# A change to a kernel

A Trainium2 kernel in Tile for eight cores. Each change is traced through the code before it is run; then its result is given, and at the end why.

## The inputs

From the reference program:

~~~python
kernel_name = 'mk_seq_postln_d2_jaxref_r4_4c2688'
~~~

The reference program's inputs, by name, type and shape, before any split over the cores:

~~~text
L0_attn_x: bfloat16 [2, 1024, 512]
L0_attn_Wk: bfloat16 [512, 512]
L0_attn_Wv: bfloat16 [512, 512]
L0_attn_Wr: bfloat16 [512, 512]
L0_attn_Wo: bfloat16 [512, 512]
L0_attn_time_decay: bfloat16 [16, 32]
L0_attn_time_first: bfloat16 [16, 32]
L0_ffn_SU_ug: bfloat16 [512]
L0_ffn_SU_dp: bfloat16 [2048]
L0_ffn_Wscale_ug: bfloat16 [4096]
L0_ffn_Wscale_dp: bfloat16 [512]
L0_ffn_W_up: bfloat16 [2048, 512]
L0_ffn_W_gate: bfloat16 [2048, 512]
L0_ffn_W_down: bfloat16 [512, 2048]
L1_attn_qkv_w: bfloat16 [1536, 512]
L1_attn_qkv_b: bfloat16 [1536]
L1_attn_out_w: bfloat16 [512, 512]
L1_attn_out_b: bfloat16 [512]
L1_ffn_router_w: bfloat16 [8, 512]
L1_ffn_shared_gate: bfloat16 [352, 512]
L1_ffn_shared_up: bfloat16 [352, 512]
L1_ffn_shared_down: bfloat16 [512, 352]
L1_ffn_w_gate: bfloat16 [8, 352, 512]
L1_ffn_w_up: bfloat16 [8, 352, 512]
L1_ffn_w_down: bfloat16 [8, 512, 352]
~~~

## The kernel

This version passes the check below.

~~~python
import math
import ml_dtypes
import numpy as np
import concourse.bass as bass
from concourse import mybir
ALL = ("core_a", "core_b", "hbm")
GRP = [list(range(8))]
F32 = mybir.dt.float32
BF = mybir.dt.bfloat16
ACT = mybir.ActivationFunctionType
ALU = mybir.AluOpType
AX = mybir.AxisListType
BFNP = ml_dtypes.bfloat16
def input_shard_spec():
    quad = ("core_b", "hbm")
    return {
        "L0_attn_x": ("core_a", None, None),
        "L0_attn_Wk": (quad, None),
        "L0_attn_Wv": (quad, None),
        "L0_attn_Wr": (quad, None),
        "L0_attn_Wo": (ALL, None),
        "L0_attn_time_decay": (quad, None),
        "L0_attn_time_first": (quad, None),
        "L0_ffn_W_up": (ALL, None),
        "L0_ffn_W_gate": (ALL, None),
        "L0_ffn_W_down": (ALL, None),
        "L0_ffn_Wscale_dp": (ALL,),
        "L1_attn_out_w": (ALL, None),
        "L1_ffn_shared_gate": (ALL, None),
        "L1_ffn_shared_up": (ALL, None),
        "L1_ffn_shared_down": (ALL, None),
        "L1_ffn_w_gate": (ALL, None, None),
        "L1_ffn_w_up": (ALL, None, None),
        "L1_ffn_w_down": (None, ALL, None),
    }
REGION = {"early": 0, "moe": 0, "ffn": 78336, "late": 78336, "ext": 135680, "msg": 135680}
ORDERED = {mybir.EngineType.PE, mybir.EngineType.Activation, mybir.EngineType.DVE}
def _hadamard(n):
    h = np.ones((1, 1), np.float32)
    while h.shape[0] < n:
        h = np.block([[h, h], [h, -h]])
    return h
def _rope_table():
    freqs = np.arange(0, 32, 2, dtype=np.float32) / np.float32(32)
    ang = np.arange(1024, dtype=np.float32)[:, None] * freqs[None, :]
    emb = np.concatenate([np.sin(ang), np.cos(ang)], axis=-1).astype(np.float32)
    return np.ascontiguousarray(np.tile(emb.T, (4, 1)))
def kernel(tc, ins, outs):
    nc = tc.nc
    out = outs[0]
    pid = nc.partition_id()
    h128 = _hadamard(128)
    tri = (np.arange(128)[None, :] >= np.arange(128)[:, None]).astype(np.float32)
    c_const = nc.inline_tensor(
        np.concatenate([np.eye(128, dtype=np.float32), h128, -h128, tri], axis=1).astype(BFNP), name="c_const"
    )
    c_rope = nc.inline_tensor(_rope_table(), name="c_rope")
    sel = np.zeros((9, 8, 396), np.float32)
    for e in range(8):
        sel[e, e, :352] = 0.5
    sel[8, :, 352:] = 0.5
    c_sel = nc.inline_tensor(sel.reshape(9, 3168).astype(BFNP), name="c_sel")
    with (
        tc.sbuf_pool(name="sb", bufs=1) as sb,
        tc.sbuf_pool(name="ov", bufs=1) as ov_pool,
    ):
        def T(shape, dt=BF, name=None):
            return sb.tile(shape, dt, name=name)
        cursor = {}
        def O_(region, shape, dt=BF, name=None, at=None):
            size = int(np.prod(shape[1:])) * (4 if dt == F32 else 2)
            size = (size + 31) // 32 * 32
            base = REGION[region] + (cursor.get(region, 0) if at is None else at)
            if at is None:
                cursor[region] = cursor.get(region, 0) + size
            return ov_pool.tile(shape, dt, name=name, offset=base)
        chain = []
        def bcast(dst, src, pattern, form):
            with tc.collective(replica_groups=GRP, shared_outs=[dst], sems=1, stream=len(chain)) as cc:
                (recv,) = cc.sems
                inc = cc.remote_dma_broadcast_einops(dst, src, remote_sem=recv, **{form: pattern})
                cc.wait_inc(recv, inc, acquire=[dst])
                trig = cc.last_trigger
            if chain:
                tc.add_manual_dep(
                    trig.ins,
                    chain[-1].ins.name,
                    mybir.DependencyInfo(mybir.DependencyClass.NoSync, mybir.DependencyReason.DATA),
                    reason="exchange order",
                )
            chain.append(trig)
        ld = nc.sync.dma_start
        idle = T([128, 512], BF, "idle")
        nc.vector.memset(idle[:], 0.0)
        tdff = T([128, 4], F32, "tdff")
        nc.vector.memset(tdff[:], 0.0)
        nc.scalar.activation(tdff[:, 3:4], tdff[:, 3:4], ACT.Exp)
        consts = T([128, 512], BF, "consts")
        ld(out=consts[:], in_=c_const[:, :])
        ident = consts[:, 0:128]
        had = consts[:, 128:384].rearrange("p (a b) -> p a b", a=2)
        tri_t = consts[:, 384:512]
        wkvr = O_("early", [128, 3, 512], BF, "wkvr")
        ld(out=wkvr[:, 0, :], in_=ins["L0_attn_Wk"][:, :])
        x_at = cursor["early"]
        x = O_("early", [128, 8, 512], BF, "x")
        xv = ins["L0_attn_x"][0].rearrange("(n p) h -> p n h", p=128)
        for n in range(2):
            ld(out=x[:, 2 * n : 2 * n + 2, :], in_=xv[:, 2 * n : 2 * n + 2, :])
        tdf = T([128, 2], BF, "tdf")
        ld(out=tdf[:, 0:1], in_=ins["L0_attn_time_decay"].rearrange("h (s o) -> (h s) o", o=1))
        ld(out=tdf[:, 1:2], in_=ins["L0_attn_time_first"].rearrange("h (s o) -> (h s) o", o=1))
        ld(out=wkvr[:, 1, :], in_=ins["L0_attn_Wv"][:, :])
        ld(out=wkvr[:, 2, :], in_=ins["L0_attn_Wr"][:, :])
        for n in range(2, 4):
            ld(out=x[:, 2 * n : 2 * n + 2, :], in_=xv[:, 2 * n : 2 * n + 2, :])
        wo_r = O_("early", [64, 512], BF, "wo_r")
        ld(out=wo_r[:], in_=ins["L0_attn_Wo"][:, :])
        gu_r = O_("early", [128, 2, 2, 512], BF, "gu_r")
        for g, k in enumerate(("L0_ffn_W_gate", "L0_ffn_W_up")):
            ld(out=gu_r[:, g, :, :], in_=ins[k].rearrange("(a p) h -> p a h", p=128))
        wd_r = O_("early", [64, 2048], BF, "wd_r")
        ld(out=wd_r[:], in_=ins["L0_ffn_W_down"][:, :])
        moe_r = O_("ffn", [88, 2, 4, 512], BF, "moe_r", at=48 * 1024)
        moe_h = O_("ext", [44, 2, 512], BF, "moe_h")
        for g, (wk, sk) in enumerate((("L1_ffn_w_gate", "L1_ffn_shared_gate"), ("L1_ffn_w_up", "L1_ffn_shared_up"))):
            ld(out=moe_r[:, g, :, :], in_=ins[wk][0].rearrange("(a p) h -> p a h", p=88))
            ld(out=moe_h[:, g, :], in_=ins[sk][:, :])
        qkv_r = O_("ext", [64, 3, 512], BF, "qkv_r")
        ld(
            out=qkv_r[:],
            in_=ins["L1_attn_qkv_w"].rearrange("(a p) h -> p a h", p=512)[bass.ds(pid * 64, 64), :, :],
        )
        md_r = O_("ext", [64, 8, 396], BF, "md_r")
        ld(out=md_r[:, :, 0:352], in_=ins["L1_ffn_w_down"].rearrange("e h i -> h e i"))
        ld(out=md_r[:, :, 352:396], in_=ins["L1_ffn_shared_down"].rearrange("h (e i) -> h e i", e=8))
        vecs = T([52, 128], BF, "vecs")
        ld(out=vecs[48:52, :], in_=ins["L0_ffn_SU_ug"].rearrange("(n p) -> n p", p=128))
        ld(out=vecs[0:32, :], in_=ins["L0_ffn_Wscale_ug"].rearrange("(n p) -> n p", p=128))
        ld(out=vecs[32:48, :], in_=ins["L0_ffn_SU_dp"].rearrange("(n p) -> n p", p=128))
        wsdp = T([64, 1], BF, "wsdp")
        ld(out=wsdp[:], in_=ins["L0_ffn_Wscale_dp"].rearrange("(n o) -> n o", o=1))
        ow_r = O_("ext", [64, 512], BF, "ow_r")
        ld(out=ow_r[:], in_=ins["L1_attn_out_w"][:, :])
        rt_r = T([8, 512], BF, "rt_r")
        ld(out=rt_r[:], in_=ins["L1_ffn_router_w"][:, :])
        xres = O_("early", [128, 2, 512], BF, "xres")
        ld(
            out=xres[:], in_=ins["L0_attn_x"][0, bass.ds((pid % 4) * 256, 256), :].rearrange("(t p) h -> p t h", p=128)
        )
        rope = T([128, 256], F32, "rope")
        ld(out=rope[:], in_=c_rope[:, bass.ds((pid % 4) * 256, 256)])
        rows = T([1, 1024], BF, "rows")
        ld(out=rows[:, 0:512], in_=ins["L1_attn_qkv_b"][1024:1536].rearrange("(o n) -> o n", o=1))
        ld(out=rows[:, 512:1024], in_=ins["L1_attn_out_b"].rearrange("(o n) -> o n", o=1))
        brow = T([1, 8, 2, 64], BF, "brow")
        for a in range(2):
            ld(
                out=brow[:, :, a, :],
                in_=ins["L1_attn_qkv_b"][a * 512 : a * 512 + 512].rearrange("(o s d) -> o s d", o=1, s=8),
            )
        ones = T([128, 128], BF, "ones")
        nc.gpsimd.memset(ones[:], 1.0)
        eps5 = T([128, 1], F32, "eps5")
        nc.gpsimd.memset(eps5[:], 1e-5)
        eps6 = T([128, 1], F32, "eps6")
        nc.gpsimd.memset(eps6[:], 1e-6)
        with tc.manual_schedule(engines=ORDERED), tc.psum_pool(name="psA", bufs=1) as psA:
            def bank(dt=F32, name="bk"):
                if dt == F32:
                    return psA.tile([128, 512], F32, name=name, tag="bk", bufs=8)
                return psA.tile([128, 1024], BF, name=name, tag="bk", bufs=8)
            def V_(out, in_):
                nc.vector.tensor_copy(out, in_)
            def A_(out, in_):
                nc.scalar.copy(out, in_)
            def keep_busy(dst, n):
                for _ in range(n):
                    nc.tensor.matmul(dst, idle[:, 0:128], idle[:], start=True, stop=True)
            keep_busy(bank(F32, "warm")[:], 7)
            wT = O_("early", [128, 3, 4, 128], BF, "wT")
            xT = O_("early", [128, 4, 1024], BF, "xT")
            rw = O_("early", [128, 2, 4, 256], BF, "rw")
            wt_s = O_("early", [128, 1024], F32, "wt_s")
            wv_s = O_("early", [128, 1024], F32, "wv_s")
            den = O_("early", [128, 1024], F32, "den")
            num = O_("early", [128, 1024], F32, "num")
            th = O_("early", [128, 1024], BF, "th")
            gu_s = O_("early", [128, 2, 2, 4, 128], BF, "gu_s")
            def prep_w(n, cp):
                pt = bank(BF, "ptw")
                for k in range(4):
                    nc.tensor.transpose(pt[:, k * 128 : (k + 1) * 128], wkvr[:, n, k * 128 : (k + 1) * 128], ident)
                cp(wT[:, n].rearrange("p k o -> p (k o)"), pt[:, 0:512])
            def prep_x(n0, cp):
                pt = bank(BF, "ptx")
                for j in range(2):
                    for k in range(4):
                        nc.tensor.transpose(
                            pt[:, (k * 2 + j) * 128 : (k * 2 + j + 1) * 128],
                            x[:, n0 + j, k * 128 : (k + 1) * 128],
                            ident,
                        )
                cp(xT[:, :, n0 * 128 : n0 * 128 + 256], pt[:].rearrange("p (k j) -> p k j", k=4))
            e10 = float(np.exp(np.float32(10.0)))
            em10 = float(np.exp(np.float32(-10.0)))
            rv = rw[:, 0].rearrange("p q f -> p (q f)")
            rv2 = rw[:, 1].rearrange("p q f -> p (q f)")
            def proj(half, n):
                sl = slice(half * 512, half * 512 + 512)
                pk = bank(F32, f"p{n}")
                for k in range(4):
                    nc.tensor.matmul(pk[:], wT[:, n, k, :], xT[:, k, sl], start=(k == 0), stop=(k == 3))
                if n == 0:
                    nc.scalar.activation(wt_s[:, sl], pk[:], ACT.Exp)
                if n == 2:
                    nc.scalar.activation(th[:, sl], pk[:], ACT.Tanh, scale=0.5)
                return pk
            def mix(half, pv):
                mixa(half, pv)
                mixb(half)
            def mixa(half, pv):
                sl = slice(half * 512, half * 512 + 512)
                nc.vector.tensor_scalar(wt_s[:, sl], wt_s[:, sl], em10, e10, ALU.max, ALU.min)
                if half == 0:
                    nc.vector.tensor_scalar(wt_s[:, 0:1], wt_s[:, 0:1], tdff[:, 1:2], None, ALU.mult)
                nc.vector.tensor_tensor(wv_s[:, sl], wt_s[:, sl], pv[:], ALU.mult)
            def mixb(half):
                sl = slice(half * 512, half * 512 + 512)
                dec = tdff[:, 0:1].to_broadcast([128, 512])
                i0 = 0.0 if half == 0 else den[:, 511:512]
                i1 = 0.0 if half == 0 else num[:, 511:512]
                nc.vector.tensor_tensor_scan(den[:, sl], dec, wt_s[:, sl], i0, ALU.mult, ALU.add)
                nc.vector.tensor_tensor_scan(num[:, sl], dec, wv_s[:, sl], i1, ALU.mult, ALU.add)
            def inv(half):
                sl = slice(half * 512, half * 512 + 512)
                nc.scalar.activation(wt_s[:, sl], den[:, sl], ACT.Ln, bias=eps6[:])
                nc.scalar.activation(wt_s[:, sl], wt_s[:, sl], ACT.Exp, scale=-1.0)
            def gated(half):
                sl = slice(half * 512, half * 512 + 512)
                nc.vector.tensor_tensor(wv_s[:, sl], num[:, sl], wt_s[:, sl], ALU.mult)
                nc.vector.scalar_tensor_tensor(rv[:, sl], th[:, sl], 1.0, wv_s[:, sl], ALU.add, ALU.mult)
                nc.vector.tensor_copy(rv2[:, sl], rv[:, sl])
            prep_w(0, V_)
            prep_x(0, V_)
            nc.scalar.activation(tdff[:, 2:3], tdf[:, 0:1], ACT.Exp)
            nc.scalar.activation(tdff[:, 0:1], tdff[:, 2:3], ACT.Exp, scale=-1.0)
            nc.scalar.activation(tdff[:, 1:2], tdf[:, 1:2], ACT.Exp)
            prep_x(2, A_)
            prep_w(1, V_)
            prep_w(2, V_)
            prep_x(4, V_)
            prep_x(6, A_)
            proj(0, 0)
            pv0 = proj(0, 1)
            proj(0, 2)
            mix(0, pv0)
            h4 = _hadamard(4)
            def gu_t(k, cp):
                pt = bank(BF, "ptgu")
                for g in range(2):
                    for hf in range(2):
                        c0 = (g * 2 + hf) * 128
                        nc.tensor.transpose(pt[:, c0 : c0 + 128], gu_r[:, g, hf, k * 128 : (k + 1) * 128], ident)
                cp(
                    gu_s[:, :, :, k, :].rearrange("p h g i -> p g h i"),
                    pt[:, 0:512].rearrange("p (g h i) -> p g h i", g=2, h=2),
                )
            proj(1, 0)
            wo_s = O_("early", [128, 4, 64], BF, "wo_s")
            pt = bank(BF, "ptwo")
            for k in range(4):
                nc.tensor.transpose(pt[:, k * 64 : (k + 1) * 64], wo_r[:, k * 128 : (k + 1) * 128], ident[0:64, 0:64])
            nc.scalar.activation(wo_s[:].rearrange("p k o -> p (k o)"), pt[:, 0:256], ACT.Copy, scale=0.5)
            WO = O_("early", [128, 8, 256], BF, "WO")
            bcast(WO[:], wo_s[:].rearrange("p k o -> p (k o)"), "R p f -> S p R f", "repeat")
            pv1 = proj(1, 1)
            gu_t(0, A_)
            gu_t(1, A_)
            mixa(1, pv1)
            gu_t(2, V_)
            gu_t(3, V_)
            proj(1, 2)
            nc.scalar.preload_act_table_set("natural_log_exp_and_others")
            inv(0)
            wsf = T([64, 1], F32, "wsf")
            nc.vector.tensor_scalar(wsf[:], wsdp[:], 1.0 / math.sqrt(2048.0), None, ALU.mult)
            diag = T([64, 64], F32, "diag")
            nc.vector.tensor_scalar(diag[:], ident[0:64, 0:64], wsf[:, 0:1], None, ALU.mult)
            onesf = T([64, 128], F32, "onesf")
            nc.gpsimd.memset(onesf[:], 1.0)
            mixb(1)
            gated(0)
            inv(1)
            gated(1)
            RWD = O_("early", [128, 8, 256], BF, "RWD")
            bcast(RWD[:], rw[:].rearrange("p a q f -> p (a q) f"), "R p S f -> S p R f", "rearrange")
            GU = [O_("ffn", [128, 8, 1024], BF, f"GU{hf}") for hf in range(2)]
            for hf in range(2):
                bcast(GU[hf][:], gu_s[:, hf].rearrange("p g k i -> p (g k i)"), "R p f -> S p R f", "repeat")
            ptv = bank(BF, "ptv")
            nc.tensor.transpose(ptv[:, 0:52], vecs[0:52, :], ident[0:52, 0:52])
            vT = T([128, 52], F32, "vT")
            su_ug = T([128, 4], F32, "su_ug")
            rtT = T([128, 4, 8], BF, "rtT")
            for k in range(4):
                nc.tensor.transpose(ptv[:, 64 + k * 8 : 72 + k * 8], rt_r[:, k * 128 : (k + 1) * 128], ident[0:8, 0:8])
            ptwd = bank(BF, "ptwd")
            for j in range(16):
                nc.tensor.transpose(ptwd[:, j * 64 : (j + 1) * 64], wd_r[:, j * 128 : (j + 1) * 128], ident[0:64, 0:64])
            ptq = bank(BF, "ptq")
            for k in range(4):
                for a in range(3):
                    c0 = k * 192 + a * 64
                    nc.tensor.transpose(ptq[:, c0 : c0 + 64], qkv_r[:, a, k * 128 : (k + 1) * 128], ident[0:64, 0:64])
                c0 = 768 + k * 64
                nc.tensor.transpose(ptq[:, c0 : c0 + 64], ow_r[:, k * 128 : (k + 1) * 128], ident[0:64, 0:64])
            ptm = {}
            for g in range(2):
                for kk in range(2):
                    pt = bank(BF, "ptm")
                    for k2 in range(2):
                        ks = slice((kk * 2 + k2) * 128, (kk * 2 + k2 + 1) * 128)
                        for a in range(4):
                            c0 = k2 * 400 + a * 88
                            nc.tensor.transpose(pt[:, c0 : c0 + 88], moe_r[:, g, a, ks], ident[0:88, 0:88])
                        c0 = k2 * 400 + 352
                        nc.tensor.transpose(pt[:, c0 : c0 + 44], moe_h[:, g, ks], ident[0:44, 0:44])
                    ptm[g, kk] = pt
            mdf = md_r[:].rearrange("p e i -> p (e i)")
            ptmd = []
            for part in range(2):
                pt = bank(BF, "ptmd")
                for j in range(16 if part == 0 else 9):
                    b = part * 16 + j
                    w = min(128, 3168 - b * 128)
                    nc.tensor.transpose(pt[0:w, j * 64 : (j + 1) * 64], mdf[:, b * 128 : b * 128 + w], ident[0:64, 0:64])
                ptmd.append(pt)
            A_(vT[:], ptv[:, 0:52])
            A_(su_ug[:], ptv[:, 48:52])
            A_(rtT[:].rearrange("p k e -> p (k e)"), ptv[:, 64:96])
            wdT = O_("early", [128, 1024], BF, "wdT")
            A_(wdT[:], ptwd[:])
            pb = bank(F32, "pb")
            nc.tensor.matmul(pb[:, 0:64], onesf[:], diag[:], start=True, stop=True)
            wsB = T([128, 64], F32, "wsB")
            A_(wsB[:], pb[:, 0:64])
            qkv_s = T([128, 4, 192], BF, "qkv_s")
            ow_s = T([128, 4, 64], BF, "ow_s")
            A_(qkv_s[:].rearrange("p k i -> p (k i)"), ptq[:, 0:768])
            A_(ow_s[:].rearrange("p k o -> p (k o)"), ptq[:, 768:1024])
            mg_s = [T([128, 4, 396], BF, f"mg_s{g}") for g in range(2)]
            for g in range(2):
                for kk in range(2):
                    (A_, V_)[kk](
                        mg_s[g][:, 2 * kk : 2 * kk + 2, :],
                        ptm[g, kk][:, 0:800].rearrange("p (k i) -> p k i", k=2)[:, :, 0:396],
                    )
            keep_busy(bank(F32, "warm")[:], 5)
            wdv = wdT[:].rearrange("p (ah f) -> p ah f", ah=4)
            bt0 = O_("early", [128, 16, 64], F32, "bt0", at=x_at)
            bt1 = O_("early", [128, 16, 64], F32, "bt1", at=x_at + 4096)
            for ap in range(2):
                pd = bank(F32, "pd")
                for u in range(2):
                    for a2 in range(4):
                        s = 0 if h4[ap * 2 + u, a2] > 0 else 1
                        nc.tensor.matmul(
                            pd[:, u * 256 : (u + 1) * 256], had[:, s, :], wdv[:, a2, :], start=(a2 == 0), stop=(a2 == 3)
                        )
                nc.vector.tensor_tensor(
                    bt0[:, ap * 8 : ap * 8 + 8, :],
                    pd[:].rearrange("p (j o) -> p j o", o=64),
                    wsB[:].unsqueeze(1).to_broadcast([128, 8, 64]),
                    ALU.mult,
                )
            md_s = T([128, 25, 64], BF, "md_s")
            nc.gpsimd.memset(md_s[:, 24, :], 0.0)
            A_(md_s[:, 0:16, :].rearrange("p b o -> p (b o)"), ptmd[0][:])
            A_(md_s[:, 16:24, :].rearrange("p b o -> p (b o)"), ptmd[1][:, 0:512])
            A_(md_s[0:96, 24, :], ptmd[1][0:96, 512:576])
            wd_s = O_("early", [128, 16, 64], BF, "wd_s")
            def wd_stage(s, cur, nxt):
                d = 1 << s
                cv = cur[:].rearrange("p (n two d) o -> p n two d o", two=2, d=d)
                nv = nxt[:].rearrange("p (n two d) o -> p n two d o", two=2, d=d)
                nc.vector.tensor_tensor(nv[:, :, 0], cv[:, :, 0], cv[:, :, 1], ALU.add)
                nc.gpsimd.tensor_tensor(nv[:, :, 1], cv[:, :, 0], cv[:, :, 1], ALU.subtract)
            wd_stage(0, bt0, bt1)
            wd_stage(1, bt1, wd_s)
            wsu = T([128, 16], F32, "wsu")
            nc.vector.tensor_tensor(wsu[:], vT[:, 0:16], vT[:, 32:48], ALU.mult)
        with tc.manual_schedule(engines=ORDERED), tc.psum_pool(name="psB", bufs=1, reuse_waits="tile") as ps:
            def big(name="big"):
                return ps.tile([128, 2, 512], F32, name=name, tag="big", bufs=2)
            def sm(dt=F32, name="sm"):
                if dt == F32:
                    return ps.tile([128, 512], F32, name=name, tag="sm", bufs=2)
                return ps.tile([128, 1024], BF, name=name, tag="sm", bufs=2)
            def accum(t, name):
                return ps.tile([128, 512], F32, name=name, tag=f"acc{t}", bufs=1)
            def ln_stats(pre):
                st = sb.tile([128, 6], F32, name="lnst", tag="lnst", bufs=2)
                mv = sb.tile([128, 8], F32, name="lnmv", tag="lnmv", bufs=2)
                nc.vector.bn_stats(st[:], pre)
                nc.vector.bn_aggr(mv[:, 0:2], st[:])
                return mv
            def rstd_dve(mv):
                v, y0, a, y1 = mv[:, 4:5], mv[:, 5:6], mv[:, 6:7], mv[:, 7:8]
                nc.vector.tensor_scalar(v, mv[:, 1:2], 1e-5, 256.0, ALU.add, ALU.mult)
                nc.vector.tensor_scalar(
                    y0.bitcast(mybir.dt.int32), v.bitcast(mybir.dt.int32), -0.5, float(0x5F3759DF), ALU.mult, ALU.add
                )
                nc.vector.scalar_tensor_tensor(a, y0, v, y0, ALU.mult, ALU.mult)
                nc.vector.scalar_tensor_tensor(y1, a, 3.0, y0, ALU.subtract, ALU.mult)
                nc.vector.scalar_tensor_tensor(a, y1, v, y1, ALU.mult, ALU.mult)
                nc.vector.scalar_tensor_tensor(mv[:, 2:3], a, 12.0, y1, ALU.subtract, ALU.mult)
            def rstd_act(mv):
                nc.scalar.activation(mv[:, 4:5], mv[:, 1:2], ACT.Ln, bias=eps5[:])
                nc.scalar.activation(mv[:, 2:3], mv[:, 4:5], ACT.Exp, scale=-0.5)
            def ln_apply(mv, pre, dst_bf):
                nc.vector.tensor_scalar(dst_bf, pre, mv[:, 0:1], mv[:, 2:3], ALU.subtract, ALU.mult)
            def ln_f32(mv, pre, dst_f32):
                nc.vector.scalar_tensor_tensor(mv[:, 3:4], mv[:, 0:1], -1.0, mv[:, 2:3], ALU.mult, ALU.mult)
                nc.scalar.activation(dst_f32, pre, ACT.Identity, bias=mv[:, 3:4], scale=mv[:, 2:3])
            def xb_tile(name):
                return sb.tile([128, 512], BF, name=name, tag="xb", bufs=2)
            def transpose_tokens(src, name):
                dst = sb.tile([128, 4, 128], BF, name=name + "T", tag="xTt", bufs=4)
                pt = sm(BF, "pt" + name)
                for k in range(4):
                    nc.tensor.transpose(pt[:, k * 128 : (k + 1) * 128], src[:, k * 128 : (k + 1) * 128], ident)
                nc.vector.tensor_copy(dst[:].rearrange("p k j -> p (k j)"), pt[:, 0:512])
                return dst
            pre = [T([128, 512], F32, f"pre{t}") for t in range(2)]
            x1 = [T([128, 512], F32, f"x1_{t}") for t in range(2)]
            x2 = [T([128, 512], F32, f"x2_{t}") for t in range(2)]
            rbase = (pid // 4) * 4
            WOv = WO[:].rearrange("p r (k o) -> p k r o", k=4)
            x1T = [None, None]
            def wo_mm(t):
                po = sm(F32, "po")
                nc.tensor.matmul(po[:], ident, xres[:, t, :], start=True, stop=False)
                for k in range(4):
                    nc.tensor.matmul(
                        po[:], RWD[:, bass.ds(rbase + k, 1), t * 128 : (t + 1) * 128].rearrange("p o f -> p (o f)"),
                        WOv[:, k], start=False, stop=(k == 3),
                    )
                return po
            QKV = T([128, 4, 8, 192], BF, "QKV")
            OW = T([128, 8, 256], BF, "OW")
            order = [(hf, R) for hf in range(2) for R in range(8)]
            hT = [[None] * 4, [None] * 4]
            acc = [None, None]
            def ffn_up(t, j):
                if j == 0:
                    acc[t] = accum(t, f"acc{t}")
                pgu = big("pgu")
                sil = [sb.tile([128, 128], BF, name="sil", tag="sil", bufs=12) for m in range(4)]
                hT[t][j] = O_("ffn", [128, 4, 128], BF, f"hT{t}{j}", at=48 * 1024 + (t * 4 + j) * 1024)
                for m in range(4):
                    hf, R = order[4 * j + m]
                    W = GU[hf][:, R].rearrange("p (g k i) -> p g k i", g=2, k=4)
                    for g in range(2):
                        for k in range(4):
                            nc.tensor.matmul(
                                pgu[:, g, m * 128 : (m + 1) * 128],
                                W[:, g, k, :],
                                x1T[t][:, k, :],
                                start=(k == 0),
                                stop=(k == 3),
                            )
                for m in range(4):
                    hf, R = order[4 * j + m]
                    ia = 2 * R + hf
                    nc.scalar.activation(
                        sil[m][:], pgu[:, 0, m * 128 : (m + 1) * 128], ACT.Silu, scale=vT[:, 16 + ia : 17 + ia]
                    )
                for m in range(4):
                    hf, R = order[4 * j + m]
                    ia = 2 * R + hf
                    nc.vector.scalar_tensor_tensor(
                        hT[t][j][:, m, :],
                        pgu[:, 1, m * 128 : (m + 1) * 128],
                        wsu[:, ia : ia + 1],
                        sil[m][:],
                        ALU.mult,
                        ALU.mult,
                    )
            def ffn_down(t, j):
                for n in range(4 * j, 4 * j + 4):
                    hf, R = order[n]
                    nc.tensor.matmul(acc[t][:], hT[t][j][:, n % 4, :], WDv[:, 2 * R + hf], start=(n == 0), stop=(n == 15))
            def ffn_ln(t):
                nc.vector.tensor_tensor(pre[t][:], acc[t][:], x1[t][:], ALU.add)
                x2b = xb_tile("x2b")
                mv = ln_stats(pre[t][:])
                (rstd_dve, rstd_act)[t](mv)
                ln_apply(mv, pre[t][:], x2b[:])
                return x2b, mv
            QKM = [O_("msg", [128, 8, 196], BF, f"QKM{t}") for t in range(2)]
            qk_s = [O_("msg", [128, 8, 196], BF, f"qk_s{t}") for t in range(2)]
            def qkv(t, x2T):
                v34 = qk_s[t][:, :, 128:196].rearrange("p s (h d) -> p s h d", h=2)
                nc.gpsimd.memset(qk_s[t][:, :, 128:196], 1.0)
                for half in range(2):
                    pq = sm(F32, "pq")
                    for s4 in range(4):
                        S = half * 4 + s4
                        dst = pq[:, s4 * 128 : (s4 + 1) * 128]
                        for k in range(4):
                            nc.tensor.matmul(dst, QKV[:, k, S, 0:128], x2T[:, k, :], start=(k == 0), stop=False)
                        nc.tensor.matmul(
                            dst, brow[:, S].rearrange("o a d -> o (a d)"), ones[0:1, :], start=False, stop=True
                        )
                    nc.vector.tensor_tensor(
                        qk_s[t][:, half * 4 : half * 4 + 4, 0:128],
                        pq[:].rearrange("p (s f) -> p s f", s=4),
                        rope[:, t * 128 : (t + 1) * 128].unsqueeze(1).to_broadcast([128, 4, 128]),
                        ALU.mult,
                    )
                pvp = accum(t, "pvp")
                for k in range(4):
                    nc.tensor.matmul(pvp[:], x2T[:, k, :], QKV[:, k, :, 128:192], start=(k == 0), stop=False)
                nc.tensor.matmul(pvp[:], ones[0:1, :], rows[:, 0:512], start=False, stop=True)
                nc.scalar.copy(v34[:, :, :, 0:32], pvp[:].rearrange("p (s h d) -> p s h d", s=8, h=2))
                bcast(QKM[t][:], qk_s[t][:], "R p S f -> S p R f", "rearrange")
            def had_t(src):
                signed = sb.tile([128, 4, 128], BF, name="x1sT", tag="xTt", bufs=4)
                pt = ps.tile([128, 1024], BF, name="ptx1", tag="acc0", bufs=1)
                for k in range(4):
                    nc.tensor.transpose(pt[:, k * 128 : (k + 1) * 128], src[:, k * 128 : (k + 1) * 128], ident)
                for k in range(4):
                    nc.vector.tensor_scalar(
                        signed[:, k, :], pt[:, k * 128 : (k + 1) * 128], su_ug[:, k : k + 1], None, ALU.mult
                    )
                return signed
            def had_mm(signed):
                ph = ps.tile([128, 512], F32, name="ph", tag="acc1", bufs=1)
                for a in range(4):
                    for a2 in range(4):
                        s = 0 if h4[a, a2] > 0 else 1
                        nc.tensor.matmul(
                            ph[:, a * 128 : (a + 1) * 128], had[:, s, :], signed[:, a2, :], start=(a2 == 0), stop=(a2 == 3)
                        )
                dst = sb.tile([128, 4, 128], BF, name="x1T", tag="xTt", bufs=4)
                nc.scalar.activation(
                    dst[:].rearrange("p k j -> p (k j)"), ph[:], ACT.Copy, scale=1.0 / math.sqrt(512.0)
                )
                return dst
            po0, po1 = wo_mm(0), wo_mm(1)
            x1b0, x1b1 = xb_tile("x1b"), xb_tile("x1b")
            mv0 = ln_stats(po0[:])
            rstd_act(mv0)
            mv1 = ln_stats(po1[:])
            rstd_act(mv1)
            ln_apply(mv0, po0[:], x1b0[:])
            sg0 = had_t(x1b0)
            ln_apply(mv1, po1[:], x1b1[:])
            nc.scalar.preload_act_table_set("silu_and_others")
            x1T[0] = had_mm(sg0)
            ln_f32(mv0, po0[:], x1[0][:])
            sg1 = had_t(x1b1)
            ffn_up(0, 0)
            x1T[1] = had_mm(sg1)
            ln_f32(mv1, po1[:], x1[1][:])
            WD = O_("ffn", [128, 8, 1024], BF, "WD")
            bcast(WD[:], wd_s[:].rearrange("p a o -> p (a o)"), "R p f -> S p R f", "repeat")
            WDv = WD[:].rearrange("p r (a o) -> p a r o", a=16)
            bcast(QKV[:], qkv_s[:], "R p k i -> S p k R i", "repeat")
            bcast(OW[:], ow_s[:].rearrange("p k o -> p (k o)"), "R p f -> S p R f", "repeat")
            ffn_up(0, 1)
            MG = [O_("moe", [128, 4, 8, 396], BF, f"MG{g}") for g in range(2)]
            bcast(MG[0][:], mg_s[0][:], "R p k i -> S p k R i", "repeat")
            ffn_up(0, 2)
            ffn_up(0, 3)
            ffn_up(1, 0)
            for j in range(4):
                ffn_down(0, j)
            x2b, mv0 = ffn_ln(0)
            ffn_up(1, 1)
            ffn_down(1, 0)
            x2T0 = transpose_tokens(x2b, "x2")
            ln_f32(mv0, pre[0][:], x2[0][:])
            ffn_up(1, 2)
            ffn_down(1, 1)
            qkv(0, x2T0)
            ffn_up(1, 3)
            ffn_down(1, 2)
            bcast(MG[1][:], mg_s[1][:], "R p k i -> S p k R i", "repeat")
            kT = [O_("late", [64, 8, 128], BF, f"kT{t}", at=t * 2048) for t in range(2)]
            def k_rows(t):
                for b in range(2):
                    nc.vector.tensor_copy(kT[t][:, b * 4 : b * 4 + 4, :], QKM[t][64:128, b * 4 : b * 4 + 4, 0:128])
            sc = 1.0 / math.sqrt(32.0)
            BANKS = (
                (((0, 0),), ((2, 1), (6, 3)), ((4, 2), (3, 2)), ((1, 1), (5, 3))),
                (((1, 0),), ((3, 1), (6, 3)), ((5, 2), (4, 2)), ((7, 3), (2, 1)), ((0, 0),)),
            )
            where = [{}, {}]
            for t in range(2):
                for n, bk in enumerate(BANKS[t]):
                    c = 0
                    for j, s0 in bk:
                        for s in range(s0, 4):
                            where[t][(j, s)] = (n, c)
                            c += 128
                    assert c == 512
            o_s = [O_("late", [128, 8, 2, 32], BF, f"o_s{t}", at=24 * 1024 + t * 1024) for t in range(2)]
            O = [O_("late", [128, 8, 64], BF, f"O{t}", at=26 * 1024 + t * 1024) for t in range(2)]
            def score_tile(t, b, n, P):
                u = t * 2 + b
                pss = big("pss")
                c = 0
                for j, s0 in BANKS[t][n]:
                    w = (4 - s0) * 128
                    for h in range(2):
                        hp = slice(h * 32, h * 32 + 32)
                        nc.tensor.matmul(
                            pss[:, h, c : c + w],
                            kT[j % 2][hp, b * 4 + j // 2, :],
                            QKM[t][hp, b * 4 + s0 : b * 4 + 4, 0:128],
                            start=True,
                            stop=True,
                            tile_position=(h * 32, 0),
                        )
                    c += w
                Pn = O_("late", [128, 2, 512], BF, f"P{u}{n}", at=4096 + (u % 2) * 10240 + n * 2048)
                nc.scalar.activation(Pn[:], pss[:], ACT.Exp, scale=sc)
                if t == 0 and n == 1:
                    diag = Pn[:].rearrange("p h (c f) -> p h c f", f=128)[:, :, 0:4:3, :]
                    nc.vector.tensor_tensor(
                        diag, diag, tri_t.unsqueeze(1).unsqueeze(1).to_broadcast([128, 2, 2, 128]), ALU.mult
                    )
                elif n < 3 + t:
                    diag = Pn[:, :, 0:128]
                    nc.vector.tensor_tensor(diag, diag, tri_t.unsqueeze(1).to_broadcast([128, 2, 128]), ALU.mult)
                P.append(Pn)
            def value_rows(t, b, P, pvt, s):
                pv = pvt[:, 0:272].rearrange("p (s h d) -> p s h d", s=4, h=2)
                for h in range(2):
                    last = 2 * s + t
                    for j in range(last + 1):
                        n, c = where[t][(j, s)]
                        nc.tensor.matmul(
                            pv[:, s, h, 0:33],
                            P[n][:, h, c : c + 128],
                            QKM[j % 2][:, b * 4 + j // 2, 128 + h * 34 : 128 + h * 34 + 33],
                            start=(j == 0),
                            stop=(j == last),
                        )
            def normalise(t, b, pvt):
                pv = pvt[:, 0:272].rearrange("p (s h d) -> p s h d", s=4, h=2)
                rec = sb.tile([128, 4, 2], F32, name="rec", tag="rec", bufs=2)
                nc.vector.reciprocal(rec[:], pv[:, :, :, 32])
                nc.vector.tensor_tensor(
                    o_s[t][:, b * 4 : b * 4 + 4, :, :],
                    pv[:, :, :, 0:32],
                    rec[:].unsqueeze(3).to_broadcast([128, 4, 2, 32]),
                    ALU.mult,
                )
            def o_exchange(t):
                bcast(O[t][:], o_s[t][:].rearrange("p s h d -> p s (h d)"), "R p S d -> S p R d", "rearrange")
            OWv = OW[:].rearrange("p r (k o) -> p k r o", k=4)
            x3 = x1
            x3T = [None, None]
            def out_mm(t, oT):
                po2 = sm(F32, "po2")
                nc.tensor.matmul(po2[:], ones[0:1, :], rows[:, 512:1024], start=True, stop=False)
                for k in range(4):
                    nc.tensor.matmul(po2[:], oT[:, k, :], OWv[:, k], start=False, stop=(k == 3))
                return po2
            def out_ln(t, po2):
                nc.vector.tensor_tensor(pre[t][:], po2[:], x2[t][:], ALU.add)
                x3b = xb_tile("x3b")
                mv = ln_stats(pre[t][:])
                (rstd_act, rstd_dve)[t](mv)
                ln_apply(mv, pre[t][:], x3b[:])
                return x3b, mv
            sel_t = O_("late", [9, 3168], BF, "sel_t", at=30 * 1024)
            ld(out=sel_t[:], in_=c_sel[:, :])
            combT = [T([9, 128], BF, f"combT{t}") for t in range(2)]
            for t in range(2):
                nc.gpsimd.memset(combT[t][:], 1.0)
            def router(t):
                plg = sm(F32, "plg")
                for k in range(4):
                    nc.tensor.matmul(plg[:, 0:8], x3T[t][:, k, :], rtT[:, k, :], start=(k == 0), stop=(k == 3))
                lg = sb.tile([128, 8], F32, name="lg", tag="lg", bufs=2)
                m8 = sb.tile([128, 8], F32, name="m8", tag="m8", bufs=2)
                ex = sb.tile([128, 10], F32, name="ex", tag="ex", bufs=2)
                mk = sb.tile([128, 8], F32, name="mk", tag="mk", bufs=2)
                comb = sb.tile([128, 8], BF, name="comb", tag="comb", bufs=2)
                nc.vector.tensor_copy(lg[:], plg[:, 0:8])
                nc.vector.max(m8[:], lg[:])
                nc.vector.tensor_scalar(ex[:, 9:10], m8[:, 0:1], -1.0, None, ALU.mult)
                nc.scalar.activation(ex[:, 0:8], lg[:], ACT.Exp, bias=ex[:, 9:10], accum_out=ex[:, 8:9])
                nc.vector.reciprocal(ex[:, 8:9], ex[:, 8:9])
                nc.vector.scalar_tensor_tensor(mk[:], lg[:], m8[:, 1:2], ex[:, 0:8], ALU.is_ge, ALU.mult)
                nc.vector.tensor_scalar(comb[:], mk[:], ex[:, 8:9], None, ALU.mult)
                return comb
            def comb_rows(t, comb):
                pt = sm(BF, "ptc")
                nc.tensor.transpose(pt[0:8, 0:128], comb[:], ident)
                nc.vector.tensor_copy(combT[t][0:8, :], pt[0:8, 0:128])
            hE = [O_("late", [128, 26, 128], BF, f"hE{t}", at=4096 + t * 10240) for t in range(2)]
            MD = [O_("moe", [128, 8, n * 64], BF, f"MD{n}") for n in (12, 13)]
            MDv = [MD[i][:].rearrange("p r (b o) -> p b r o", o=64) for i in range(2)]
            G = [MG[g][:].rearrange("p k r i -> p k (r i)") for g in range(2)]
            accE = [None, None]
            def moe_mm(t, j):
                bs = [b for b in range(4 * j, 4 * j + 4) if b < 25]
                w = 128 if len(bs) == 4 else 96
                n = len(bs) * 128
                pgu = big("pge")
                for m, b in enumerate(bs):
                    for g in range(2):
                        for k in range(4):
                            nc.tensor.matmul(
                                pgu[0:w, g, m * 128 : (m + 1) * 128],
                                G[g][:, k, b * 128 : b * 128 + w],
                                x3T[t][:, k, :],
                                start=(k == 0),
                                stop=(k == 3),
                            )
                tg = sb.tile([128, 512], BF, name="tg", tag="tg", bufs=3)
                nc.scalar.activation(tg[0:w, 0:n], pgu[0:w, 0, 0:n], ACT.Tanh, scale=0.5)
                return bs, w, n, pgu, tg
            def moe_gate(t, j, state):
                bs, w, n, pgu, tg = state
                pc = sm(F32, "pc")
                for m, b in enumerate(bs):
                    nc.tensor.matmul(
                        pc[0:w, m * 128 : (m + 1) * 128], sel_t[:, b * 128 : b * 128 + w], combT[t][:], start=True, stop=True
                    )
                nc.vector.scalar_tensor_tensor(tg[0:w, 0:n], tg[0:w, 0:n], 1.0, pc[0:w, 0:n], ALU.add, ALU.mult)
                nc.vector.tensor_tensor(
                    hE[t][0:w, 4 * j : 4 * j + len(bs), :].rearrange("p b f -> p (b f)"),
                    tg[0:w, 0:n],
                    pgu[0:w, 1, 0:n],
                    ALU.mult,
                )
            def moe_up(t, j):
                moe_gate(t, j, moe_mm(t, j))
            def moe_down(t, j):
                if j == 0:
                    accE[t] = accum(t, f"accE{t}")
                for b in range(4 * j, min(4 * j + 4, 25)):
                    w = min(128, 3168 - b * 128)
                    nc.tensor.matmul(accE[t][:], hE[t][0:w, b, :], MDv[b // 12 if b < 24 else 1][0:w, b - 12 if b >= 12 else b], start=(b == 0), stop=(b == 24))
            ov = out.rearrange("b (r t p) h -> t p (b r) h", t=2, p=128)
            def finish(t):
                nc.vector.scalar_tensor_tensor(pre[t][:], x3[t][:], 2.0, accE[t][:], ALU.mult, ALU.add)
                mv = ln_stats(pre[t][:])
                (rstd_dve, rstd_act)[t](mv)
                y = xb_tile("y")
                parts = 1 + t
                w = 512 // parts
                for c in range(parts):
                    cs = slice(c * w, c * w + w)
                    ln_apply(mv, pre[t][:, cs], y[:, cs])
                    Y = O_("late", [128, 8, w], BF, f"Y{t}{c}", at=(20 * 1024 + 768, c * 4096)[t])
                    bcast(Y[:], y[:, cs], "R p f -> S p R f", "repeat")
                    for r in range(0, 8, 4):
                        nc.sync.dma_start(out=ov[t][:, r : r + 4, cs], in_=Y[:, r : r + 4, :])
            units = [(0, 0), (0, 1), (1, 0), (1, 1)]
            Ps = [[] for _ in units]
            pvt = [None] * 4
            def S_(u, n):
                score_tile(*units[u], n, Ps[u])
            def V_rows(u, rows_):
                for s in rows_:
                    if s == 0:
                        pvt[u] = accum(u % 2, "pvt")
                    value_rows(*units[u], Ps[u], pvt[u], s)
                if 3 in rows_:
                    normalise(*units[u], pvt[u])
            k_rows(0)
            nc.scalar.preload_act_table_set("natural_log_exp_and_others")
            S_(0, 0)
            ffn_down(1, 3)
            x2b1, mv1 = ffn_ln(1)
            S_(0, 1)
            S_(1, 0)
            warm = sm(F32, "warm")
            for _ in range(5):
                nc.tensor.matmul(warm[:], idle[:, 0:128], idle[:], start=True, stop=True)
            x2T1 = transpose_tokens(x2b1, "x2")
            qkv(1, x2T1)
            S_(1, 1)
            bcast(MD[0][:], md_s[:, 0:12, :].rearrange("p b o -> p (b o)"), "R p f -> S p R f", "repeat")
            k_rows(1)
            ln_f32(mv1, pre[1][:], x2[1][:])
            S_(0, 2)
            S_(0, 3)
            S_(1, 2)
            V_rows(0, (0, 1))
            S_(1, 3)
            V_rows(0, (2, 3))
            S_(2, 0)
            V_rows(1, (0, 1, 2))
            S_(2, 1)
            V_rows(1, (3,))
            o_exchange(0)
            bcast(MD[1][:], md_s[:, 12:25, :].rearrange("p b o -> p (b o)"), "R p f -> S p R f", "repeat")
            S_(2, 2)
            S_(2, 3)
            S_(2, 4)
            S_(3, 0)
            V_rows(2, (0, 1))
            S_(3, 1)
            oT0 = transpose_tokens(O[0][:].rearrange("p r d -> p (r d)"), "O")
            V_rows(2, (2,))
            S_(3, 2)
            po2 = out_mm(0, oT0)
            V_rows(2, (3,))
            S_(3, 3)
            S_(3, 4)
            x3b, mv0 = out_ln(0, po2)
            ln_f32(mv0, pre[0][:], x3[0][:])
            V_rows(3, (0, 1))
            x3T[0] = transpose_tokens(x3b, "x3")
            comb0 = router(0)
            V_rows(3, (2, 3))
            o_exchange(1)
            nc.scalar.preload_act_table_set("exp_and_others")
            st0 = moe_mm(0, 0)
            comb_rows(0, comb0)
            st1 = moe_mm(0, 1)
            moe_gate(0, 0, st0)
            moe_gate(0, 1, st1)
            moe_down(0, 0)
            oT1 = transpose_tokens(O[1][:].rearrange("p r d -> p (r d)"), "O")
            moe_up(0, 2)
            moe_down(0, 1)
            x3b1, mv1 = out_ln(1, out_mm(1, oT1))
            moe_up(0, 3)
            ln_f32(mv1, pre[1][:], x3[1][:])
            moe_down(0, 2)
            moe_up(0, 4)
            moe_down(0, 3)
            x3T[1] = transpose_tokens(x3b1, "x3")
            comb1 = router(1)
            moe_up(0, 5)
            moe_down(0, 4)
            comb_rows(1, comb1)
            moe_up(0, 6)
            moe_down(0, 5)
            moe_up(1, 0)
            moe_down(0, 6)
            finish(0)
            for j in range(1, 7):
                moe_up(1, j)
                moe_down(1, j - 1)
            nc.scalar.preload_act_table_set("natural_log_exp_and_others")
            moe_down(1, 6)
            finish(1)
~~~

## The check

Each version is built for the chip and then run in the instruction-level simulator with its race detector on. The run must end, and the outputs must be finite and agree with the reference within bounds. A version can fail by a data race, a semaphore race, a deadlock, NaN or inf, wrong values, a read of memory that it has not written, or a refusal by the build. The simulator fills memory that was never written with NaN and refuses most reads of bytes that still belong to an earlier tile. Tile gives a tile its slot at its first write; tiles of one tag take their slots in the order in which the code first writes them, while other ready work may be reordered; a deadlock over slots is found when the kernel is built.

## Change 1, to the kernel above

~~~diff
--- before.py
+++ after.py
@@ -653,12 +653,111 @@
                 pv = pvt[:, 0:272].rearrange("p (s h d) -> p s h d", s=4, h=2)
                 rec = sb.tile([128, 4, 2], F32, name="rec", tag="rec", bufs=2)
                 nc.vector.reciprocal(rec[:], pv[:, :, :, 32])
+                in_lo = sb.tile([128, 8], F32, name="in_lo", tag="in_lo", bufs=2)
+                recf = rec[:].rearrange("p s h -> p (s h)")
+                nc.vector.tensor_scalar(in_lo[:], recf, 1e-30, None, ALU.is_gt)
+                nc.vector.scalar_tensor_tensor(in_rng[t][:, b * 8 : b * 8 + 8], recf, 1e25, in_lo[:], ALU.is_lt, ALU.mult)
                 nc.vector.tensor_tensor(
                     o_s[t][:, b * 4 : b * 4 + 4, :, :],
                     pv[:, :, :, 0:32],
                     rec[:].unsqueeze(3).to_broadcast([128, 4, 2, 32]),
                     ALU.mult,
                 )
+            in_rng = [T([128, 16], BF, f"in_rng{t}") for t in range(2)]
+            count = [T([1, 1], mybir.dt.int32, f"count{t}") for t in range(2)]
+            def count_rows(t):
+                pct = sm(F32, "pct")
+                nc.tensor.matmul(pct[0:1, 0:16], ones[:, 0:1], in_rng[t][:], start=True, stop=True)
+                with nc.allow_low_precision("a count up to 2048 is exact"):
+                    nc.vector.tensor_reduce(count[t][:], pct[0:1, 0:16], AX.X, ALU.add)
+            def exact_attention(t):
+                good = nc.values_load(
+                    count[t][:],
+                    engines=tuple(ORDERED),
+                    skip_runtime_bounds_check_because="only compared, never used as an address",
+                )
+                with tc.If(good < 2048):
+                    L = 36 * 1024 + 512
+                    neg = O_("late", [128, 2, 128], BF, f"neg{t}", at=L)
+                    kA = O_("late", [64, 2, 4, 128], BF, f"kA{t}", at=L + 512)
+                    qA = O_("late", [64, 512], BF, f"qA{t}", at=L + 2560)
+                    Pj = O_("late", [128, 8, 512], BF, f"Pj{t}", at=L + 3584)
+                    oA = O_("late", [33, 512], BF, f"oA{t}", at=L + 11776)
+                    st = O_("late", [128, 8], F32, f"st{t}", at=L + 12800)
+                    nm = O_("late", [128, 4], BF, f"nm{t}", at=L + 12832)
+                    rc = O_("late", [128, 4], F32, f"rc{t}", at=L + 12864)
+                    nc.vector.tensor_tensor(neg[:, 0, :], tri_t, ident, ALU.subtract)
+                    nc.vector.tensor_scalar(neg[:, 0, :], neg[:, 0, :], -1e30, None, ALU.mult)
+                    nc.vector.tensor_scalar(neg[:, 1, :], tri_t, 1.0, 1e30, ALU.subtract, ALU.mult)
+                    nc.vector.memset(kA[32:64], 0.0)
+                    nc.vector.memset(kA[32:33], 1.0)
+                    nc.vector.memset(qA[32:64, :], 0.0)
+                    nc.vector.memset(st[:], -1e30)
+                    for b in range(2):
+                        for h in range(2):
+                            hp = slice(h * 32, h * 32 + 32)
+                            for s in range(4):
+                                pss = big("psq")
+                                for par, w in ((0, (s + 1) * 128), (1, (s + t) * 128)):
+                                    if w == 0:
+                                        continue
+                                    nc.tensor.matmul(
+                                        pss[:, par, 0:w],
+                                        QKM[t][hp, b * 4 + s, 0:128],
+                                        kT[par][hp, b * 4 : b * 4 + w // 128, :],
+                                        start=True,
+                                        stop=True,
+                                        tile_position=(h * 32, 0),
+                                    )
+                                dg = pss[:, t, s * 128 : s * 128 + 128]
+                                nc.vector.tensor_tensor(dg, dg, neg[:, 0, :], ALU.add)
+                                for par, w in ((0, (s + 1) * 128), (1, (s + t) * 128)):
+                                    if w:
+                                        nc.vector.tensor_reduce(
+                                            st[:, par * 4 + s : par * 4 + s + 1], pss[:, par, 0:w], AX.X, ALU.max
+                                        )
+                            nc.vector.tensor_tensor(st[:, 0:4], st[:, 0:4], st[:, 4:8], ALU.max)
+                            nc.vector.tensor_scalar(nm[:], st[:, 0:4], -1.0, None, ALU.mult)
+                            pt = sm(BF, "ptn")
+                            for s in range(4):
+                                nc.tensor.transpose(pt[0:1, s * 128 : s * 128 + 128], nm[:, s : s + 1], ident)
+                            nc.vector.tensor_copy(qA[32:33, :], pt[0:1, 0:512])
+                            nc.vector.tensor_copy(
+                                qA[0:32, :].rearrange("p (s f) -> p s f", s=4), QKM[t][hp, b * 4 : b * 4 + 4, 0:128]
+                            )
+                            for par in range(2):
+                                nc.vector.tensor_copy(kA[0:32, par], kT[par][hp, b * 4 : b * 4 + 4, :])
+                            js = [(j, max(0, (j - t + 1) // 2)) for j in range(7 + t)]
+                            for j, s0 in js:
+                                pss = big("psk")
+                                nc.tensor.matmul(
+                                    pss[:, 0, s0 * 128 : 512], kA[:, j % 2, j // 2, :], qA[:, s0 * 128 : 512], start=True, stop=True
+                                )
+                                if j % 2 == t:
+                                    dg = pss[:, 0, s0 * 128 : s0 * 128 + 128]
+                                    nc.vector.tensor_tensor(dg, dg, neg[:, 1, :], ALU.add)
+                                nc.scalar.activation(Pj[:, j, s0 * 128 : 512], pss[:, 0, s0 * 128 : 512], ACT.Exp, scale=sc)
+                            pv = sm(F32, "pvk")
+                            for j, s0 in js:
+                                nc.tensor.matmul(
+                                    pv[0:33, s0 * 128 : 512],
+                                    QKM[j % 2][:, b * 4 + j // 2, 128 + h * 34 : 128 + h * 34 + 33],
+                                    Pj[:, j, s0 * 128 : 512],
+                                    start=(j == 0),
+                                    stop=(j == 6 + t),
+                                )
+                            nc.vector.tensor_copy(oA[:], pv[0:33, :])
+                            pt = sm(BF, "pto")
+                            for s in range(4):
+                                nc.tensor.transpose(pt[:, s * 34 : s * 34 + 33], oA[:, s * 128 : s * 128 + 128], ident[0:33, 0:33])
+                            pv = pt[:, 0:136].rearrange("p (s d) -> p s d", s=4)
+                            nc.vector.reciprocal(rc[:], pv[:, :, 32])
+                            nc.vector.tensor_tensor(
+                                o_s[t][:, b * 4 : b * 4 + 4, h, :],
+                                pv[:, :, 0:32],
+                                rc[:].unsqueeze(2).to_broadcast([128, 4, 32]),
+                                ALU.mult,
+                            )
             def o_exchange(t):
                 bcast(O[t][:], o_s[t][:].rearrange("p s h d -> p s (h d)"), "R p S d -> S p R d", "rearrange")
             OWv = OW[:].rearrange("p r (k o) -> p k r o", k=4)
@@ -801,10 +900,12 @@
             V_rows(1, (0, 1, 2))
             S_(2, 1)
             V_rows(1, (3,))
+            S_(2, 2)
+            count_rows(0)
+            S_(2, 3)
+            exact_attention(0)
             o_exchange(0)
             bcast(MD[1][:], md_s[:, 12:25, :].rearrange("p b o -> p (b o)"), "R p f -> S p R f", "repeat")
-            S_(2, 2)
-            S_(2, 3)
             S_(2, 4)
             S_(3, 0)
             V_rows(2, (0, 1))
@@ -822,10 +923,12 @@
             x3T[0] = transpose_tokens(x3b, "x3")
             comb0 = router(0)
             V_rows(3, (2, 3))
+            st0 = moe_mm(0, 0)
+            count_rows(1)
+            comb_rows(0, comb0)
+            exact_attention(1)
             o_exchange(1)
             nc.scalar.preload_act_table_set("exp_and_others")
-            st0 = moe_mm(0, 0)
-            comb_rows(0, comb0)
             st1 = moe_mm(0, 1)
             moe_gate(0, 0, st0)
             moe_gate(0, 1, st1)
~~~

### Trace

1. Hunks in order.
 - `normalise`: adds `in_lo` (tag `in_lo`, 2 bufs, 32 B) and two DVE ops writing `in_rng[t][:, b*8:b*8+8]`.
 - New `in_rng` (bf16 [128,16]) and `count` (int32 [1,1]), two of each.
 - `count_rows`: one matmul into an `sm` tile and a DVE reduce to int32.
 - `exact_attention`: a register load on PE, ACT and DVE, then a `tc.If` using `big`, `sm` and eight overlay tiles at `late` + 37376.
 - First schedule hunk: `S_(2, 2)` and `S_(2, 3)` move ahead of `o_exchange(0)`, with the count and branch around them.
 - Second: `moe_mm(0, 0)` and `comb_rows(0, comb0)` move ahead of `o_exchange(1)` and the table preload.

2. Names. `normalise` uses `in_rng`, assigned after the `def`. It is first called from `V_rows(0, (2, 3))`, far below, so the closure is bound. `AX` exists, and `sc`, `kT`, `tri_t` and `QKM` are bound before the first call.

3. Flag writes. `recf` is [128,8]; `in_lo` is 1.0 or 0.0; the second op has two SBUF inputs, both at partition 0. For t=0, unit 0 writes columns 0..7 and unit 1 columns 8..15, both before `count_rows(0)`. For t=1, `V_rows(2, (3,))` and `V_rows(3, (2, 3))` do the same before `count_rows(1)`. All 16 columns are written before being read.

4. Count. The matmul has K=128, M=1, N=16; 0/1 values in bf16 sum to at most 128 per column, 2048 in total, exact in fp32. The int32 reduce sits inside `allow_low_precision`. With every denominator in range, `good < 2048` is false and the old output stands. A denominator of inf gives a reciprocal of 0, failing `is_gt 1e-30`, so the fallback is meant for that case.

5. SBUF space is tight. The overlay ends at 135680 + 12544 (`msg`: 4 × 3136) = 148224.
 - `sb`, padded to 32 B: `idle` through `eps6` 8864; `wsf` through `wsu` 13024, giving 21888; `lnst`, `lnmv`, `xb`, `xTt` 6272, giving 28160; `pre`, `x1`, `x2` 12288, giving 40448; `QKV`, `OW` 16384, giving 56832; `sil` 3072, `combT` 512, `rec` 64, router tiles 384, `tg` 3072, giving 63936.
 - The old total is 212160. The new tiles add 64 + 64 + 64 = 192, giving 212352. The Trainium skill's SBUF page gives about 208 KiB usable, about 212,800, so about 450 B remain. It fits.

6. Overlay offsets. `sel_t` ends at 30720 + 6336 = 37056, below L = 37376. `neg` takes 512 B, `kA` 2048, `qA` 1024, `Pj` 8192, `oA` 1024, and three tiles 32 each: the end is 50272, below the `ext` base at 57344 relative. The given offsets match these sizes. The range covers `WD` (32768..49152) and `hT00`, `hT01`. Does anything still read them? The last `WD` reader is `ffn_down(1, 3)`, ahead of `exact_attention(0)` in PE order, and Tile tracks the overlap. The `Y` tiles end at 29440, so no later remote write hits this range.

7. Moved scores. `P22` and `P23` lie where `P02` and `P03` lay; their readers are in `V_rows(0, ...)`, already issued. `big` tiles there are freed by their Exp. Nothing else depended on `o_exchange(0)` coming first.

8. Row maximum, t=0. s=0: par 0 has w=128, par 1 has w=0 and is skipped, so `st[:, 4:5]` keeps the memset -1e30. s=3: w=512 and 384. For t=1 both are (s+1)*128. Query tile 2s+t sees exactly those keys. `neg[:, 0]` masks key > query, with queries on partitions. The DVE add reads one PSUM tensor and writes fp32 back, which is legal. K=32 operands start at 0 or 32, matching `tile_position`.

9. Second pass. `kA` rows 0..31 are keys, row 32 ones and 33..63 zeros; `qA` row 32 is minus the maximum and 33..63 zeros. All 64 rows are written before the K=64 matmul. For t=0, `js` has s0 = 0,1,1,2,2,3,3, and for t=1 0,0,1,1,2,2,3,3; the diagonal case `j % 2 == t` falls at s0. `Pj` is read only over the columns written. `pv` starts over all 512 columns at j=0 and accumulates subsets without another clear.

10. Transposes. `nm[:, s:s+1]` gives [1,128] in bf16. `oA` gives 33 elements at column s*34: the start is 4-byte aligned, and by the Trainium skill's PSUM page an odd count only zeroes the half-word after it, column 33 of the block, which is never used. `rc` is fp32, and the final multiply has one PSUM input.

11. Slots in the second branch. `st0 = moe_mm(0, 0)` keeps a `pge` tile until `moe_gate(0, 0, st0)`, which follows the branch. Does `psq` or `psk` then starve? `big` has two slots and `pge` holds one. Each `psq` is finished by its DVE reduces, and each `psk` by its Exp, before another is required. The scheduler takes a slot from the free pool, so the other slot can serve them one after another, and no reader of theirs waits on `moe_gate`. If slots rotated strictly this would be a cycle, but slots are granted at first write from what is free.

12. `sm` in the branch: `ptn`, `pvk` and `pto` never need more than two at once. `plg`, `pct` and `ptc` are evacuated before it. The accumulator tags are not used there.

13. Tables. Tanh in `moe_mm(0, 0)` now precedes the `exp_and_others` preload. The Trainium skill's ScalarE page says the back end puts a load before every activation that needs one, so this costs time rather than values.

14. Branch and ordering. `count[t]` is written by DVE and loaded by PE, ACT and DVE, the only engines working inside. No collective is inside, so cores may branch differently. `o_exchange(t)` reads `o_s` after the block, a dependency Tile tracks. `kT` is used later than before, but `hE` starts at 4096 and `Y10` comes only in `finish(1)`. How the builder combines `tc.If` with `manual_schedule` is not shown.

15. Weighing. No definite fault was met. The riskiest new access is the `big` tile inside the second branch while `pge` is held; it closes on the free-pool grant and on each score tile's own readers. What remains is builder behaviour around the branch. The forecast is a pass, with a build refusal or slot deadlock the likeliest alternatives.

Verdict before the run: it passes the check (chance of passing: 70 in 100).

### Result

The version deadlocked.

~~~text
concourse.bass_interp.DeadlockException: Deadlock detected!
Tile Y10_2974 (needed by I-2976, InstRemoteDMABroadcastHostgenTriggerAnt from kernel.py::79) is waiting for a slot of tag 'offset=78336 bytes=4096 bufs=1 align_bytes=32' of pool 'ov' (bufs=1); live tiles on the bytes of that tag's free slots: kT0_1156, kT1_1157.
Tile Y00_2705 (needed by I-2707, InstRemoteDMABroadcastHostgenTriggerAnt from kernel.py::79) is waiting for a slot of tag 'offset=99584 bytes=8192 bufs=1 align_bytes=32' of pool 'ov' (bufs=1); live tiles on the bytes of that tag's free slots: O1_1161, o_s1_1159.
Tile psq_2011 (needed by I-1995, BassTileConditionalBlock from kernel.py::679) is waiting for a slot of tag 'big' of pool 'psB' (bufs=2); only 1 of that tag's slots is held (by pge_1949), but this control-flow block can't start until as many are free as its body uses.
If the tiles on a line above must be live at the same time, raise bufs= for their tag or give some of them another tag.
If tiles on the same bytes must be live at the same time, give one of them other bytes, for example with offset= or a larger ring window.
Core 0, ins I-2334, InstRemoteDMABroadcastHostgenTriggerAnt from kernel.py::81 deadlocked waiting for instruction I-2250, InstTensorTensor from kernel.py::755 to complete in instruction I-2334
Core 0, ins I-2334, InstRemoteDMABroadcastHostgenTriggerAnt from kernel.py::81 deadlocked waiting for instruction I-2170, InstTensorTensor from kernel.py::755 to complete in instruction I-2334
Core 0, ins I-2335, InstRemoteWaitInc from kernel.py::82 deadlocked waiting for instruction I-2334, InstRemoteDMABroadcastHostgenTriggerAnt from kernel.py::81 to complete in instruction I-2335
Core 0, ins I-2336, InstLoadActFuncSet from kernel.py::931 deadlocked waiting for instruction I-1995, BassTileConditionalBlock from kernel.py::679 to start in instruction I-2336
[cut]
~~~

## Trying a fix

The deciding line is that of `psq_2011`: block I-1995 needs tag `big`, whose two slots include one held by `pge_1949`, and may not start until as many are free as its body uses. Step 11 assumed that the body could cycle through one slot; the block claims its slots before it starts. `st0 = moe_mm(0, 0)`, moved ahead of `exact_attention(1)`, creates that `pge`; its last reader, in `moe_gate(0, 0, st0)`, follows the branch. The block waits for the gate and the ordered engines reach the gate only past the block. `Y10_2974`, `Y00_2705` and the waits of I-2334 to I-2336 are downstream; the later lines are cut. While the body takes its `psq` and `psk` tiles from `big`, a repair must leave both slots free at the branch. Returning `st0` behind the preload does so without another PSUM slot. Ahead of `exact_attention(0)`, every `pss` ends at its Exp, so that call needs no edit.

~~~diff
--- before.py
+++ after.py
@@ -924,5 +924,4 @@
             comb0 = router(0)
             V_rows(3, (2, 3))
-            st0 = moe_mm(0, 0)
             count_rows(1)
             comb_rows(0, comb0)
@@ -930,4 +929,5 @@
             o_exchange(1)
             nc.scalar.preload_act_table_set("exp_and_others")
+            st0 = moe_mm(0, 0)
             st1 = moe_mm(0, 1)
             moe_gate(0, 0, st0)
~~~

At the second branch all `big` tiles have had their last readers, and `pct` and `ptc` leave `sm` free as well. `st0` and `st1` then take the two `big` slots and their gates release them, as in the passing kernel. No tile or byte is added. The remaining risk is a fault in the branch or register load that the deadlock hid, since the cut message comes from before any numerical comparison. That risk is moderate, so a pass is likelier. Chance of passing: 84 in 100.

The patched version passed the check.

The run confirms that both `big` slots are free at the second branch; it does not show whether any core took the branch, and the patched version was not run on a chip. The patch cures the fault. It takes back one part of the change: `moe_mm(0, 0)` no longer stands between `V_rows(3, (2, 3))` and the branch. Moving `moe_gate(0, 0, st0)` ahead of `exact_attention(1)` instead would also release `pge`, untested.

## Why change 1 failed

Tile schedules an `If` as a discrete unit: instructions outside cannot interleave with it, so here every `big` slot its body uses has to be free before it starts. Before the change `st0 = moe_mm(0, 0)` and its gate had no conditional block between them. At most two `big` tiles were live at once, and each was released by work that the engines reached in order.

On a chip. The build stops while the instructions are being ordered, so no program exists and nothing reaches a chip.

The trace in hindsight. Step 11 asked the right question and named `pge` as held, but closed with "the other slot can serve them one after another". That counts slots as if the block's tiles were granted one by one, and step 15 rests on the same count when it says that the access "closes on the free-pool grant". The printed `bufs=2`, the `psq` tile taken anew in each pass of the loop over `s`, and `moe_gate(0, 0, st0)` after `exact_attention(1)` showed the conflict.

Step 14 left "How the builder combines `tc.If` with `manual_schedule`" open, which was the place to hold the verdict back. Step 12 checked `sm` by the same one-by-one count; its conclusion holds, since `plg`, `pct` and `ptc` are read out before the block, and the patched version passed with `sm` unchanged.

Step 5's conclusion that SBUF space suffices holds: the patched version allocates the same SBUF tiles and was built.

To carry over. When a conditional block is placed between the first write of a pool tile and its last reader, count the slots of that tag that the block's body takes for tiles first written in it: as many must be free before the block starts. A slot held by a tile that the block does not use and whose last reader must come after the block deadlocks the build where the tag's remaining slots are fewer than that.
